# A change to a kernel

A Trainium2 kernel in Tile. Each change is traced through the code before it is run; then its result is given, and at the end why.

## The inputs

From the reference program:

~~~python
kernel_name = 'mk_prb_d1_jaxref_r4_ecfbfb'
def setup_inputs(seed: int=0):
    np.random.seed(seed)
    _w = jnp.asarray
    def _L0_attn_setup():
        import jax, jax.numpy as jnp
        import numpy as np
        DIM = 512
        HIDDEN = 704
        EPS = 1e-05
        key = jax.random.key(seed)
        ks = jax.random.split(key, 8)
        B, T = (4, 512)
        x = jax.random.normal(ks[0], (B, T, DIM), dtype=jnp.float32)
        Wk = jax.random.normal(ks[1], (HIDDEN, DIM), dtype=jnp.float32) / np.sqrt(DIM)
        Wr = jax.random.normal(ks[2], (HIDDEN, DIM), dtype=jnp.float32) / np.sqrt(DIM)
        Wv = jax.random.normal(ks[3], (DIM, HIDDEN), dtype=jnp.float32) / np.sqrt(HIDDEN)
        time_mix_k = jnp.ones((DIM,), dtype=jnp.float32)
        time_mix_r = jnp.ones((DIM,), dtype=jnp.float32)
        time_decay = jax.random.uniform(ks[4], (HIDDEN,), dtype=jnp.float32, minval=-0.1, maxval=-0.01)
        ln_gamma = jnp.ones((DIM,), dtype=jnp.float32)
        ln_beta = jnp.zeros((DIM,), dtype=jnp.float32)
        return {'x': x, 'time_mix_k': time_mix_k, 'time_mix_r': time_mix_r, 'Wk': Wk, 'Wr': Wr, 'Wv': Wv, 'time_decay': time_decay, 'ln_gamma': ln_gamma, 'ln_beta': ln_beta}
    _L0_attn_in = _L0_attn_setup()
    def _L0_ffn_setup():
        import jax, jax.numpy as jnp
        import numpy as np
        key = jax.random.key(seed)
        k1, k2, k3, k4, k5 = jax.random.split(key, 5)
        B, L, H, N = (2, 512, 512, 2048)
        x = jax.random.normal(k1, (B, L, H), dtype=jnp.float32)
        W0 = jax.random.normal(k2, (N, H), dtype=jnp.float32) * (1.0 / np.sqrt(H))
        bias0 = jax.random.normal(k3, (N,), dtype=jnp.float32) * 0.02
        W1 = jax.random.normal(k4, (H, N), dtype=jnp.float32) * (1.0 / np.sqrt(N))
        bias1 = jax.random.normal(k5, (H,), dtype=jnp.float32) * 0.02
        return {'x': x, 'W0': W0, 'bias0': bias0, 'W1': W1, 'bias1': bias1}
    _L0_ffn_in = _L0_ffn_setup()
    _d = {'L0_attn_x': _L0_attn_in['x'], 'L0_attn_time_mix_k': _L0_attn_in['time_mix_k'], 'L0_attn_time_mix_r': _L0_attn_in['time_mix_r'], 'L0_attn_Wk': _L0_attn_in['Wk'], 'L0_attn_Wr': _L0_attn_in['Wr'], 'L0_attn_Wv': _L0_attn_in['Wv'], 'L0_attn_time_decay': _L0_attn_in['time_decay'], 'L0_attn_ln_gamma': _L0_attn_in['ln_gamma'], 'L0_attn_ln_beta': _L0_attn_in['ln_beta'], 'L0_ffn_W0': _L0_ffn_in['W0'], 'L0_ffn_bias0': _L0_ffn_in['bias0'], 'L0_ffn_W1': _L0_ffn_in['W1'], 'L0_ffn_bias1': _L0_ffn_in['bias1']}
    _x0 = _d['L0_attn_x']
    _d['L0_attn_x'] = jax.random.normal(jax.random.fold_in(jax.random.key(seed), 1), (4, 1024, 512), dtype=_x0.dtype)
    del _x0
    return _d
~~~

## The kernel

This version passes the check below.

~~~python
from collections import defaultdict
from contextlib import ExitStack
from functools import partial
import concourse.bass as bass
import concourse.tile as tile
from concourse import mybir
from concourse.masks import make_identity
from concourse._compat import with_exitstack
F16 = mybir.dt.float16
F32 = mybir.dt.float32
F32R = mybir.dt.float32r
I32 = mybir.dt.int32
AF = mybir.ActivationFunctionType
ALU = mybir.AluOpType
P = 128
EPS = 1e-5
@with_exitstack
def time_mix_and_gelu_ffn(
    ctx: ExitStack,
    tc: tile.TileContext,
    x: bass.AP,
    mix_k: bass.AP,
    mix_r: bass.AP,
    wkT: bass.AP,
    wrT: bass.AP,
    wvT: bass.AP,
    decay: bass.AP,
    gamma: bass.AP,
    beta: bass.AP,
    w0T: bass.AP,
    bias0: bass.AP,
    w1T: bass.AP,
    bias1: bass.AP,
    out: bass.AP,
):
    nc = tc.nc
    B, T, C = x.shape
    HID = wkT.shape[1]
    N = w0T.shape[1]
    TB = 512
    NS = TB // P
    NC = C // P
    NN = N // P
    Q = 32
    S = 4096.0
    MASK = -4096
    NF = HID // P
    H0 = NF * P
    HF = P // 2
    assert HID - H0 == HF and TB == C
    blocks = [(b, t) for b in range(B) for t in range(0, T, TB)]
    LAST = len(blocks) - 1
    def pool(name, bufs, **kw):
        return ctx.enter_context(tc.tile_pool(name=name, bufs=bufs, **kw))
    wide = pool("wide", 1)
    const = pool("const", 1)
    ps_mm = pool("ps_mm", 4, space=bass.MemoryType.PSUM)
    ps_e = pool("ps_e", 4, space=bass.MemoryType.PSUM)
    dram = pool("dram", 1, space=bass.MemoryType.DRAM)
    def part(name, dtype=F32R, tag="q", bufs=48):
        return wide.tile([P, TB], dtype, tag=tag, name=name, bufs=bufs)
    def temp(name):
        return const.tile([P, TB], F32, tag="s", name=name, bufs=5)
    def small(shape, tag, name, bufs=2):
        return const.tile(shape, F32, tag=tag, name=name, bufs=bufs)
    def bank(name):
        return ps_mm.tile([P, TB], F32, tag="mm", name=name)
    def tokens_of(i, s):
        b, t0 = blocks[i]
        return b, slice(t0 + s * P, t0 + (s + 1) * P)
    def load_x(i, name, amid=lambda: None):
        xs = const.tile([P, NS, C], F32, tag="x", name=f"{name}_{i}")
        for s in range(NS):
            if s == NS // 2:
                amid()
            b, rows = tokens_of(i, s)
            nc.sync.dma_start(xs[:, s, :], x[b, rows, :])
        return xs
    FIRST = 3
    sources = (wkT, wrT)
    raw_w = {}
    def load_raw(kind, h):
        w = part(f"w{'kr'[kind]}_{h}", F32)
        raw_w[kind, h] = w.rearrange("p (c k) -> p c k", c=NC)
        src = sources[kind].rearrange("(c p) k -> p c k", p=P)
        nc.sync.dma_start(raw_w[kind, h], src[:, :, h * P : (h + 1) * P])
    x_now = load_x(0, "x", lambda: [load_raw(0, h) for h in range(FIRST)])
    ident = part("ident", F32)[:, :P]
    make_identity(nc, ident)
    nhalf = const.tile([P, NS], F32, name="nhalf")
    nc.vector.memset(nhalf, -0.5)
    eps_sb = const.tile([P, 1], F32, name="eps_sb")
    nc.vector.memset(eps_sb, EPS)
    mix_rows = part("mix_rows", F32)[: 2 * NC, :P]
    mix_sb = const.tile([P, 2 * NC], F32, name="mix_sb")
    rest_sb = const.tile([P, 2 * NC], F32, name="rest_sb")
    mk_sb, mr_sb = mix_sb[:, :NC], mix_sb[:, NC:]
    ND = NF + 1
    late_rows = part("late_rows", F32)[: ND + NN, :P]
    nc.vector.memset(late_rows[:, HF:], 0.0)
    late_sb = const.tile([P, ND + NN], F32, name="late_sb")
    w_sb, b0_sb = late_sb[:, :ND], late_sb[:, ND:]
    def rows_of(ap):
        return ap.rearrange("(c p) -> c p", p=P)
    nc.scalar.dma_start(mix_rows[:NC], rows_of(mix_k))
    nc.scalar.dma_start(mix_rows[NC:], rows_of(mix_r))
    nc.scalar.dma_start(late_rows[:NF], rows_of(decay[:H0]))
    nc.scalar.dma_start(late_rows[NF:ND, :HF], decay[H0:].rearrange("(c p) -> c p", p=HF))
    nc.scalar.dma_start(late_rows[ND:], rows_of(bias0))
    for h in range(FIRST, NF):
        load_raw(0, h)
    for h in range(NF):
        load_raw(1, h)
    raw_half = part("raw_half", F32).rearrange("p (two c k) -> p two c k", two=2, c=NC)
    for kind, src in enumerate(sources):
        nc.sync.dma_start(
            raw_half[:, kind], src.rearrange("(c p) k -> p c k", p=P)[:, :, H0:]
        )
    wv_sb = const.tile([P, NF + 1, C], F32, name="wv_sb")
    gamma_sb = const.tile([P, C], F32, name="gamma_sb")
    beta_sb = const.tile([P, C], F32, name="beta_sb")
    b1_sb = const.tile([P, C], F32, name="b1_sb")
    def load_late_constants():
        for h in range(NF):
            nc.sync.dma_start(wv_sb[:, h, :], wvT[h * P : (h + 1) * P, :])
        for half in range(2):
            nc.sync.dma_start(wv_sb[half * HF : (half + 1) * HF, NF, :], wvT[H0:, :])
        nc.sync.dma_start(gamma_sb, gamma.partition_broadcast(P))
        nc.sync.dma_start(beta_sb, beta.partition_broadcast(P))
        nc.sync.dma_start(b1_sb, bias1.partition_broadcast(P))
    def split(hi, lo, raw):
        nc.scalar.copy(hi, raw)
        nc.vector.tensor_sub(lo, raw, hi.bitcast(F32))
    G = TB // P
    w0 = {}
    w0_raw = {}
    def load_w0(g, c, **home):
        w0_raw[c, g] = raw = part(f"w0raw_{g}_{c}", F32, **home)
        nc.sync.dma_start(raw, w0T[c * P : (c + 1) * P, g * TB : (g + 1) * TB])
    def split_w0(g, c):
        w0[c, g] = part(f"w0h_{c}_{g}"), part(f"w0l_{c}_{g}")
        split(*w0[c, g], w0_raw.pop((c, g)))
    w1_dram = [dram.tile([P, 2, C], F32R, name=f"w1d_{n}") for n in range(NN)]
    w1_raw = {}
    stores = []
    def store_weights():
        while stores:
            nc.sync.dma_start(*stores.pop(0))
    def load_w1_raw(n):
        w1_raw[n] = part(f"w1raw_{n}", F32)
        nc.sync.dma_start(w1_raw[n], w1T[n * P : (n + 1) * P, :])
    def load_w1(i, n):
        if i == LAST and n >= NN - 2:
            parts = [part(f"w1_{i}_{n}_{p}") for p in range(2)]
            for p in range(2):
                nc.sync.dma_start(parts[p].bitcast(F32), w1_dram[n][:, p, :].bitcast(F32))
            return parts
        w1 = wide.tile([P, 2, C], F32R, tag="w1", name=f"w1_{i}_{n}", bufs=2)
        if i == 0:
            split(w1[:, 0, :], w1[:, 1, :], w1_raw.pop(n))
            stores.append((w1_dram[n].bitcast(F32), w1.bitcast(F32)))
        else:
            nc.sync.dma_start(w1.bitcast(F32), w1_dram[n].bitcast(F32))
        return [w1[:, p, :] for p in range(2)]
    kr_dram = {
        (kind, h): [dram.tile([P, TB], F32R, name=f"krd_{kind}_{h}_{p}") for p in range(3)]
        for kind in range(2)
        for h in range(NF)
    }
    half_w = [part(f"half_w_{kind}", tag="half", bufs=2) for kind in range(2)]
    half_w = [w.rearrange("p (c two k) -> p c two k", c=NC, two=2) for w in half_w]
    def truncated(raw, name):
        u = temp(name)
        nc.vector.tensor_scalar(u.bitcast(I32), raw.bitcast(I32), MASK, None, ALU.bitwise_and)
        return u
    def split_kr(kind, h):
        raw = raw_w.pop((kind, h)).rearrange("p c k -> p (c k)")
        name = f"{kind}_{h}"
        u = truncated(raw, f"wu_{name}")
        d = temp(f"wd_{name}")
        nc.vector.tensor_sub(d, raw, u)
        terms = [part(f"wt_{name}_{p}", tag="kr", bufs=6) for p in range(3)]
        nc.scalar.copy(terms[0], u)
        nc.scalar.activation(terms[1], d, AF.Copy, scale=S)
        nc.vector.scalar_tensor_tensor(terms[2], d, -S, u, ALU.mult, ALU.add)
        for p in range(3):
            stores.append((kr_dram[kind, h][p].bitcast(F32), terms[p].bitcast(F32)))
    def split_half():
        u = truncated(raw_half.rearrange("p two c k -> p (two c k)"), "half_u")
        u = u.rearrange("p (two c k) -> p two c k", two=2, c=NC)
        for kind in range(2):
            nc.scalar.copy(half_w[kind][:, :, 0, :], u[:, kind])
            nc.vector.tensor_sub(half_w[kind][:, :, 1, :], raw_half[:, kind], u[:, kind])
    def load_kr(j, kind, h):
        terms = [part(f"kr_{j}_{kind}_{h}_{p}", tag="kr", bufs=6) for p in range(3)]
        for p in range(3):
            nc.sync.dma_start(terms[p].bitcast(F32), kr_dram[kind, h][p].bitcast(F32))
        return [t.rearrange("p (c k) -> p c k", c=NC) for t in terms]
    def split_x(raw, name):
        u = truncated(raw, f"u{name}")
        h, l, m = (part(f"{p}{name}") for p in "hlm")
        nc.scalar.copy(h, u)
        nc.vector.tensor_sub(l, raw, u)
        nc.vector.scalar_tensor_tensor(m, l.bitcast(F32), -S, u, ALU.mult, ALU.add)
        return h, l, m
    xnT = const.tile([P, NC, TB + 1], F32, name="xnT")
    last = const.tile([P, NC, 1], F32, name="last")
    carry = const.tile([P, NF + 1], F32, name="carry")
    def rstd_of(var, name):
        n = var.shape[1]
        r = small([P, n], f"rstd{n}", name)
        nc.gpsimd.tensor_scalar_add(r, var, EPS)
        nc.gpsimd.tensor_tensor(r, r, nhalf[:, :n], ALU.pow)
        return r
    def stats_of(mv, s, src, name):
        st6 = small([P, 6], "st6", name)
        nc.vector.bn_stats(st6, src)
        nc.vector.bn_aggr(mv[:, s, :], st6)
    def normalize(dst, src, mean, rstd):
        nc.vector.tensor_scalar(dst, src, mean, rstd, ALU.subtract, ALU.mult)
    norm = {}
    def norm_stats(i, xs):
        mv = small([P, NS, 2], "mv", f"mvx_{i}")
        for s in range(NS):
            stats_of(mv, s, xs[:, s, :], f"stx_{i}_{s}")
        norm[i] = mv, rstd_of(mv[:, :, 1], f"rx_{i}")
    def norm_apply(i, xs):
        mv, rstd = norm.pop(i)
        for s in range(NS):
            normalize(xs[:, s, :], xs[:, s, :], mv[:, s, 0:1], rstd[:, s : s + 1])
    def transposed(xn, first=0, end=(P // Q) ** 2):
        src = xn.rearrange("p s (c i a) -> p s c i a", c=NC, a=Q)
        dst = xnT[:, :, 1:].rearrange("p c (s j b) -> p s c j b", s=NS, b=Q)
        for k in range(first, end):
            j, i = divmod(k, P // Q)
            nc.vector.transpose(
                dst[i * Q : (i + 1) * Q, :, :, j, :],
                src[j * Q : (j + 1) * Q, :, :, i, :],
            )
    x16s, xks, xrs = {}, {}, {}
    def mixed(i, c):
        t0 = blocks[i][1]
        now = xnT[:, c, 1:]
        if t0 > 0:
            nc.gpsimd.tensor_copy(xnT[:, c, 0:1], last[:, c, :])
        else:
            nc.vector.tensor_copy(xnT[:, c, 0:1], now[:, 0:2][:, 1:2])
        x16s[i, c] = const.tile([P, TB], F16, tag="x16", name=f"x16_{i}_{c}", bufs=4)
        nc.scalar.copy(x16s[i, c], now)
        if t0 + TB < T:
            nc.gpsimd.tensor_copy(last[:, c, :], xnT[:, c, TB : TB + 1])
        xx = temp(f"xx_{i}_{c}")
        nc.vector.tensor_sub(xx, xnT[:, c, :TB], now)
        if i == 1:
            dsts = part(f"xk_{i}_{c}", F32), part(f"xr_{i}_{c}", F32)
        else:
            dsts = temp(f"xk_{i}_{c}"), now
        for dst, m in zip(dsts, (mk_sb, mr_sb)):
            nc.vector.scalar_tensor_tensor(
                dst, xx, m[:, c : c + 1], now, ALU.mult, ALU.add
            )
        xks[i, c] = dsts[0] if i == 1 else split_x(dsts[0], f"k_{i}_{c}")
        xrs[i, c] = dsts[1]
    def split_xr(i, c):
        xrs[i, c] = split_x(xrs[i, c], f"r_{i}_{c}")
    def ffn_input(i):
        xf = [part(f"xf_{i}_{c}", tag="xf", bufs=4) for c in range(NC)]
        for c in range(NC):
            nc.scalar.copy(xf[c], x16s.pop((i, c)))
        return xf
    def product(dst, w, src, c):
        return nc.tensor.matmul(dst, w[:, c, :], src, start=(c == 0), stop=(c == NC - 1))
    def first_inputs(xs, behind):
        pts = [ps_e.tile([P, TB], F32, tag="pe", name=f"pt_0_{c}") for c in range(NC)]
        idle = bank("idle")
        tiny = bank("small")
        mix_t, late_t = tiny[:, : 2 * NC], tiny[:, 2 * NC : 2 * NC + ND + NN]
        mv = small([P, NS, 2], "mv", "mvx_0")
        dev = small([P, NS], f"rstd{NS}", "rx_0")
        rstds = {}
        for c in range(NC):
            xks[0, c] = part(f"xk_0_{c}", F32)
            xrs[0, c] = part(f"xr_0_{c}", F32)
        zeros = nc.const_aps.tensor(0.0, (P, P), F32)
        def busy(n):
            for _ in range(n):
                nc.tensor.matmul(idle[:, :P], zeros, zeros, start=True, stop=True)
        def stats(s):
            stats_of(mv, s, xs[:, s, :], f"stx_0_{s}")
            rstds[s] = rstd_of(mv[:, s, 1:], f"rx_0_{s}")
        def first_stats():
            sixes = [small([P, 6], "st6", f"stx_0_{s}") for s in range(2)]
            rstds[0] = dev[:, :1]
            nc.vector.bn_stats(sixes[0], xs[:, 0, :])
            nc.vector.bn_aggr(mv[:, 0, :], sixes[0])
            nc.scalar.activation(rstds[0], mv[:, 0, 1:], AF.Sqrt, bias=eps_sb)
            nc.vector.bn_stats(sixes[1], xs[:, 1, :])
            nc.vector.reciprocal(rstds[0], rstds[0])
            normalized(0, slice(0, P))
            normalized(0, slice(P, C))
            nc.vector.bn_aggr(mv[:, 1, :], sixes[1])
            rstds[1] = rstd_of(mv[:, 1, 1:], "rx_0_1")
        def normalized(s, cols=slice(0, C)):
            normalize(xs[:, s, cols], xs[:, s, cols], mv[:, s, 0:1], rstds[s])
        def turned(s):
            for c in range(NC):
                nc.tensor.transpose(
                    pts[c][:, s * P : (s + 1) * P], xs[:, s, c * P : (c + 1) * P], ident
                )
        def mixed_first(kind, c, a, b):
            src = pts[c]
            dst = (xks, xrs)[kind][0, c]
            scaled_x = dst if kind == 0 else temp(f"ar_0_{c}")
            j = kind * NC + c
            m = mix_sb[:, j : j + 1]
            scaled = nc.scalar.activation(
                scaled_x[:, a:b], src[:, a:b], AF.Identity, scale=rest_sb[:, j : j + 1]
            )
            def add(a, b, before):
                return nc.vector.scalar_tensor_tensor(
                    dst[:, a:b], src[:, before], m, scaled_x[:, a:b], ALU.mult, ALU.add
                )
            if a == 0:
                add(0, 1, slice(1, 2))
                a = 1
            return scaled, add(a, b, slice(a - 1, b - 1))
        def products(c, cols):
            for h, pk in enumerate(pks):
                product(pk[:, cols], raw_w[0, h], xks[0, c][:, cols], c)
        with tc.manual_schedule(
            engines={nc.scalar.engine, nc.vector.engine, nc.tensor.engine}
        ):
            nc.scalar.activation(dev[:, 1:2], eps_sb, AF.Sqrt)
            busy(10)
            nc.tensor.transpose(mix_t, mix_rows, ident[: 2 * NC, : 2 * NC])
            first_stats()
            nc.scalar.copy(mix_sb, mix_t)
            nc.scalar.activation(rest_sb, mix_t, AF.Identity, bias=1.0, scale=-1.0)
            turned(0)
            nc.tensor.transpose(late_t, late_rows, ident[: ND + NN, : ND + NN])
            busy(1)
            pks = [bank(f"pk_0_{h}") for h in range(FIRST)]
            for s in range(NS):
                cols = slice(s * P, (s + 1) * P)
                for c in range(NC):
                    if c == NC // 2 and s + 1 < NS:
                        normalized(s + 1)
                    mixed_first(0, c, cols.start, cols.stop)
                for c in range(NC):
                    if c == NC - 1 and s + 1 < NS:
                        turned(s + 1)
                    products(c, cols)
                if s == 0:
                    nc.scalar.copy(late_sb, late_t)
                    nc.scalar.activation(w_sb, w_sb, AF.Exp)
                    nc.scalar.activation(w_sb, w_sb, AF.Exp, scale=-1.0)
                if s + 2 < NS:
                    stats(s + 2)
            for c in range(NC):
                scaled, added = mixed_first(1, c, 0, TB)
        behind.enter_context(tc.issue_after(scaled.ins))
        behind.enter_context(tc.issue_after(added.ins))
        def first_x16s():
            for c, pt in enumerate(pts):
                x16s[0, c] = const.tile([P, TB], F16, tag="x16", name=f"x16_0_{c}", bufs=4)
                nc.scalar.copy(x16s[0, c], pt)
                nc.scalar.copy(last[:, c, :], pt[:, TB - 1 :])
        return first_x16s, pks
    gs, ghs, ks = {}, {}, {}
    def scanned(j, h, hw, dst, src):
        t0 = blocks[j][1]
        nc.vector.tensor_tensor_scan(
            dst[:hw],
            w_sb[:hw, h : h + 1].to_broadcast([hw, TB]),
            src[:hw],
            0.0 if t0 == 0 else carry[:hw, h : h + 1],
            ALU.mult,
            ALU.add,
        )
        if t0 + TB < T:
            nc.gpsimd.tensor_copy(carry[:hw, h : h + 1], dst[:hw, TB - 1 : TB])
    def state_tile(j, h):
        gs[j, h] = const.tile([P, TB], F32, tag="g", name=f"g_{j}_{h}", bufs=NF)
        return gs[j, h]
    def gated_half(j, st, r):
        def tokens(ap, odd):
            return ap.rearrange("p (s two t) -> p s two t", two=2, t=P)[:, :, odd, :]
        ghs[j] = const.tile([P, NS // 2, P], F32, tag="gh", name=f"gh_{j}")
        for odd in range(2):
            nc.vector.tensor_mul(
                ghs[j][odd * HF : (odd + 1) * HF], tokens(st[:HF], odd), tokens(r, odd)
            )
    def raw_k(j, h, pk=None):
        if pk is None:
            pk = bank(f"pk_{j}_{h}")
            for c in range(NC):
                product(pk, raw_w[0, h], xks[j, c], c)
        def after():
            rk = temp(f"rk_{j}_{h}")
            nc.scalar.activation(rk, pk, AF.Relu)
            scanned(j, h, P, state_tile(j, h), rk)
        return after
    def raw_r(j, h):
        pr = bank(f"pr_{j}_{h}")
        for c in range(NC):
            state["pr"] = product(pr, raw_w[1, h], xrs[j, c], c)
        def after():
            nc.vector.tensor_mul(gs[j, h], gs[j, h], pr)
        return after
    def raw_halves(j, sums):
        for c in range(NC):
            for q, sum_ in enumerate(sums):
                rows = slice(q * HF, (q + 1) * HF)
                for out_, kind, src in (
                    (sum_[:HF], 0, xks[j, c]),
                    (sum_[HF:], 1, xrs[j, c]),
                ):
                    nc.tensor.matmul(
                        out_,
                        raw_half[rows, kind, c, :],
                        src[rows],
                        start=(c == 0),
                        stop=(c == NC - 1),
                    )
        def after():
            both = temp(f"kr_{j}")
            nc.scalar.copy(both, sums[0])
            nc.vector.tensor_add(both, both, sums[1])
            rk, st = temp(f"rk_{j}_{NF}"), temp(f"st_{j}_{NF}")
            nc.scalar.activation(rk[:HF], both[:HF], AF.Relu)
            scanned(j, NF, HF, st, rk)
            gated_half(j, st, both[HF:])
        return after
    def three_pass(j, kind, h):
        xs = xks if kind == 0 else xrs
        w = ks.pop((j, kind, h))
        pa, pb = bank(f"pa_{j}_{kind}_{h}"), bank(f"pb_{j}_{kind}_{h}")
        for c in range(NC):
            for p in range(2):
                nc.tensor.matmul(
                    pa,
                    w[p][:, c, :],
                    xs[j, c][p],
                    start=(c == 0 and p == 0),
                    stop=(c == NC - 1 and p == 1),
                )
        for c in range(NC):
            product(pb, w[2], xs[j, c][2], c)
        def after():
            a, y = temp(f"a_{j}_{kind}_{h}"), temp(f"y_{j}_{kind}_{h}")
            nc.scalar.activation(a, pa, AF.Copy, scale=1.0 + 1.0 / S)
            nc.vector.scalar_tensor_tensor(y, pb, -1.0 / S, a, ALU.mult, ALU.add)
            if kind == 0:
                nc.scalar.activation(y, y, AF.Relu)
                scanned(j, h, P, state_tile(j, h), y)
            else:
                nc.vector.tensor_mul(gs[j, h], gs[j, h], y)
        return after
    def half_pass(j, kind):
        xs = xks if kind == 0 else xrs
        w = half_w[kind]
        pa = bank(f"ph_{j}_{kind}")
        for c in range(NC):
            for p in range(2):
                nc.tensor.matmul(
                    pa,
                    w[:, c].rearrange("p two k -> p (two k)"),
                    xs[j, c][p],
                    start=(c == 0 and p == 0),
                    stop=(c == NC - 1 and p == 1),
                )
        def after():
            a, y = temp(f"a_{j}_{kind}_{NF}"), temp(f"y_{j}_{kind}_{NF}")
            nc.scalar.copy(a[:HF], pa[HF:])
            nc.vector.tensor_add(y[:HF], pa[:HF], a[:HF])
            if kind == 0:
                nc.scalar.activation(y[:HF], y[:HF], AF.Relu)
                ks[j] = temp(f"st_{j}_{NF}")
                scanned(j, NF, HF, ks[j], y)
            else:
                gated_half(j, ks.pop(j), y[:HF])
        return after
    pos, zs, xres = {}, {}, {}
    def out_full(i, s):
        pos[s] = bank(f"po_{i}_{s}")
        for h in range(NF):
            nc.tensor.matmul(
                pos[s],
                gs[i, h][:, s * P : (s + 1) * P],
                wv_sb[:, h, :],
                start=(h == 0),
                stop=False,
            )
    def out_halves(i, pair):
        for s in pair:
            rows = slice(s % 2 * HF, (s % 2 + 1) * HF)
            for t in range(0, P, HF):
                nc.tensor.matmul(
                    pos[s][t : t + HF],
                    ghs[i][rows, s // 2, t : t + HF],
                    wv_sb[rows, NF, :],
                    start=False,
                    stop=True,
                )
    def residual(i, s):
        po = pos.pop(s)
        mv = small([P, 1, 2], "mv1", f"mvy_{i}_{s}", 4)
        stats_of(mv, 0, po, f"sty_{i}_{s}")
        rstd = rstd_of(mv[:, :, 1], f"ry_{i}_{s}")
        z = const.tile([P, C], F32, tag="z", name=f"z_{i}_{s}", bufs=NS)
        nc.vector.scalar_tensor_tensor(
            z, po, mv[:, 0, 0:1], gamma_sb, ALU.subtract, ALU.mult
        )
        zs[i, s] = z
        def rest():
            nc.vector.scalar_tensor_tensor(z, z, rstd, beta_sb, ALU.mult, ALU.add)
            nc.vector.tensor_add(z, z, xres[i][:, s, :])
        return rest
    def out_piece(i, s):
        out_full(i, s)
        if s % 2 == 0:
            return lambda: None
        pair = (s - 1, s)
        out_halves(i, pair)
        def after():
            rests = [residual(i, s) for s in pair]
            for rest in rests:
                rest()
        return after
    def rounded(i, s, sum_, cols=slice(0, C), base=None):
        e16 = const.tile([P, C], F16, tag="e16", name=f"e16_{i}_{s}_{cols.start}", bufs=4)
        e16 = e16[:, : cols.stop - cols.start]
        nc.vector.tensor_add(e16, sum_, (b1_sb if base is None else base)[:, cols])
        return e16
    def finish(i, s, e16, cols=slice(0, C), stores=1):
        z = zs[i, s]
        b, rows = tokens_of(i, s)
        nc.vector.tensor_add(z[:, cols], z[:, cols], e16)
        width = (cols.stop - cols.start) // stores
        for c0 in range(cols.start, cols.stop, width):
            cut = slice(c0, c0 + width)
            nc.sync.dma_start(out[b, rows, cut], z[:, cut])
    def up(i, n):
        pd = bank(f"pd_{i}_{n}")
        g, k = divmod(n, G)
        for c in range(NC):
            for p in range(2):
                nc.tensor.matmul(
                    pd,
                    w0[c, g][p][:, k * P : (k + 1) * P],
                    xf[c],
                    start=(c == 0 and p == 0),
                    stop=(c == NC - 1 and p == 1),
                )
        def after():
            d16 = const.tile([P, TB], F16, tag="d16", name=f"d16_{i}_{n}")
            nc.scalar.activation(d16, pd, AF.Gelu, bias=b0_sb[:, n : n + 1])
            if i == LAST and n >= NN - 2:
                d = part(f"d_{i}_{n}")
            else:
                d = part(f"d_{i}_{n}", tag="d", bufs=3)
            nc.scalar.copy(d, d16)
            return d
        return after
    def down(n, s, d, w1, first=0, end=NN, sum_=None, cols=slice(0, C)):
        for p in range(2):
            nc.tensor.matmul(
                pe[s] if sum_ is None else sum_,
                d[:, s * P : (s + 1) * P],
                w1[p][:, cols],
                start=(n == first and p == 0),
                stop=(n == end - 1 and p == 1),
            )
    def end_by_columns(s, chunks, base):
        first = NN - len(chunks)
        for half in range(2):
            cols = slice(half * C // 2, (half + 1) * C // 2)
            sum_ = bank(f"end_{s}_{half}")[:, : C // 2]
            for n, operands in chunks:
                down(n, s, *operands, first=first, sum_=sum_, cols=cols)
            finish(LAST, s, rounded(LAST, s, sum_, cols, base), cols)
    AHEAD = 2
    state = {}
    behind = ExitStack()
    first_x16s, pks = first_inputs(x_now, behind)
    for h in range(NF):
        raw_k(0, h, pks[h] if h < FIRST else None)()
        raw_r(0, h)()
    first_x16s()
    xf = ffn_input(0)
    with tc.issue_after(state["pr"].ins):
        sums = [ps_e.tile([P, TB], F32, tag="pe", name=f"pkr_0_{q}") for q in range(2)]
        raw_halves(0, sums)()
    for g in range(2):
        for c in range(NC):
            load_w0(g, c)
            split_w0(g, c)
    for n in range(AHEAD):
        load_w1_raw(n)
    load_late_constants()
    x_now = load_x(1, "x")
    waiting = [(up(0, n)(), load_w1(0, n)) for n in range(AHEAD)]
    norm_stats(1, x_now)
    norm_apply(1, x_now)
    transposed(x_now)
    for c in range(NC):
        load_w0(2, c)
        split_w0(2, c)
    behind.close()
    for n in range(AHEAD, AHEAD + 2):
        load_w1_raw(n)
    followers = []
    e16s = []
    with tc.manual_schedule(engines={nc.tensor.engine, nc.sync.engine}):
        for i in range(len(blocks)):
            j, j2 = i + 1, i + 2
            tail = 4 if i == LAST else 0
            by_columns = range(NS // 2, NS) if tail else ()
            pieces, bg, pre = {}, defaultdict(list), defaultdict(list)
            def put(n, fn, *args):
                bg[n].append(lambda: fn(*args))
            if i == 0:
                def first_res():
                    xres[0] = load_x(0, "xres")
                put(0, first_res)
            for s in range(NS):
                pieces[s] = [out_piece, i, s]
            if j <= LAST:
                if i == 0:
                    order = [(0, h) for h in range(NF)] + [(1, h) for h in range(NF)]
                    for k, (kind, h) in enumerate(order):
                        pieces[4 + k + kind] = [(raw_k, raw_r)[kind], j, h]
                        put(5 + k, split_kr, kind, h)
                    pieces[9] = [
                        lambda j: raw_halves(j, [bank(f"pkr_{j}_{q}") for q in range(2)]), j
                    ]
                    put(13, split_half)
                    for c in range(NC):
                        put(c, mixed, j, c)
                        put(4 + c, partial(load_w0, tag="kr", bufs=6), 3, c)
                        put(6 + c, split_w0, 3, c)
                else:
                    order = [(0, h) for h in range(NF)] + [(1, h) for h in range(NF)]
                    for k, (kind, h) in enumerate(order):
                        pieces[4 + k + 2 * kind] = [three_pass, j, kind, h]
                        def fetch(kind, h):
                            ks[j, kind, h] = load_kr(j, kind, h)
                        put((2, 3)[k] if k < 2 else 2 + k + 2 * (k > 6), fetch, kind, h)
                    pieces[9] = [half_pass, j, 0]
                    pieces[10] = [half_pass, j, 1]
                    for c in range(1, NC):
                        put(c - 1, mixed, j, c)
                    put(4, split_xr, j, 0)
                    put(8, split_xr, j, 1)
                    put(9, split_xr, j, 2)
                    put(9, split_xr, j, 3)
            if j2 <= LAST:
                def fetch_x():
                    state["x"] = load_x(j2, "x")
                put(5, fetch_x)
                put(6, lambda: norm_stats(j2, state["x"]))
                put(7, lambda: norm_apply(j2, state["x"]))
                for n, ks_ in enumerate((0, 5, 10, 16)[:-1]):
                    end = (5, 10, 16)[n]
                    put((8 if i == 0 else 10) + n, lambda a, b: transposed(state["x"], a, b), ks_, end)
                put(13, mixed, j2, 0)
            if j <= LAST:
                def fetch_res():
                    xres[j] = load_x(j, "xres")
                put(14, fetch_res)
            pe = [ps_e.tile([P, C], F32, tag="pe", name=f"pe_{i}_{s}") for s in range(NS)]
            for n in range(NN):
                ahead = n + AHEAD
                if ahead == NN and j <= LAST:
                    xf = ffn_input(j)
                nxt = (i, ahead) if ahead < NN else (j, ahead - NN)
                gelu = up(*nxt) if nxt[0] <= LAST else None
                for follow in followers:
                    follow()
                followers = []
                if gelu:
                    d = gelu()
                if n == 0:
                    for s, e16 in enumerate(e16s):
                        finish(i - 1, s, e16)
                    e16s = []
                if n < NN - tail:
                    operands = waiting.pop(0)
                    for s in range(NS):
                        down(n, s, *operands, end=NN - tail if s in by_columns else NN)
                if gelu:
                    waiting.append((d, load_w1(*nxt)))
                if n in pieces:
                    fn, *args = pieces[n]
                    followers.append(fn(*args))
                if i == 0 and n + 4 < NN:
                    load_w1_raw(n + 4)
                for fn in bg[n]:
                    fn()
                store_weights()
            if not tail:
                e16s = [rounded(i, s, pe[s]) for s in range(NS)]
    with tc.manual_schedule(engines={nc.tensor.engine, nc.vector.engine}):
        chunks = list(zip(range(NN - tail, NN), waiting))
        bases = {}
        for s in by_columns:
            bases[s] = temp(f"base_{s}")
            nc.vector.tensor_add(bases[s], pe[s], b1_sb)
        for s in range(NS):
            if s in by_columns:
                end_by_columns(s, chunks, bases[s])
            else:
                for n, operands in chunks:
                    down(n, s, *operands)
                finish(LAST, s, rounded(LAST, s, pe[s]), stores=2)
_TRANSPOSED = {"L0_attn_Wk", "L0_attn_Wr", "L0_attn_Wv", "L0_ffn_W0", "L0_ffn_W1"}
_INS = [
    "L0_attn_x",
    "L0_attn_time_mix_k",
    "L0_attn_time_mix_r",
    "L0_attn_Wk",
    "L0_attn_Wr",
    "L0_attn_Wv",
    "L0_attn_time_decay",
    "L0_attn_ln_gamma",
    "L0_attn_ln_beta",
    "L0_ffn_W0",
    "L0_ffn_bias0",
    "L0_ffn_W1",
    "L0_ffn_bias1",
]
def kernel(**inputs):
    import numpy as np
    import concourse.bacc as bacc
    from concourse.bass_utils import run_bass_kernel_spmd
    nc = bacc.Bacc("TRN2", target_bir_lowering=False, num_devices=1)
    arrays, args = {}, []
    for name in _INS:
        a = np.asarray(inputs[name])
        a = np.ascontiguousarray(a.T if name in _TRANSPOSED else a)
        arrays[f"in_{name}"] = a
        args.append(
            nc.dram_tensor(
                f"in_{name}", a.shape, mybir.dt.from_np(a.dtype), kind="ExternalInput"
            ).ap()
        )
    shape = inputs["L0_attn_x"].shape
    args.append(nc.dram_tensor("out", shape, F32, kind="ExternalOutput").ap())
    with tile.TileContext(nc) as tc:
        time_mix_and_gelu_ffn(tc, *args)
    r = run_bass_kernel_spmd(nc, [arrays], core_ids=[0])
    return r.results[0]["out"]
~~~

## The check

Each version is built for the chip and then run in the instruction-level simulator with its race detector on. The run must end, and the outputs must be finite and agree with the reference within bounds. A version can fail by a data race, a semaphore race, a deadlock, NaN or inf, wrong values, a read of memory that it has not written, or a refusal by the build. The simulator fills memory that was never written with NaN and refuses most reads of bytes that still belong to an earlier tile. Tile gives a tile its slot at its first write; tiles of one tag take their slots in the order in which the code first writes them, while other ready work may be reordered; a deadlock over slots is found when the kernel is built.

## Change 1, to the kernel above

~~~diff
--- before.py
+++ after.py
@@ -219,11 +219,13 @@
     def normalize(dst, src, mean, rstd):
         nc.vector.tensor_scalar(dst, src, mean, rstd, ALU.subtract, ALU.mult)
     norm = {}
-    def norm_stats(i, xs):
-        mv = small([P, NS, 2], "mv", f"mvx_{i}")
-        for s in range(NS):
-            stats_of(mv, s, xs[:, s, :], f"stx_{i}_{s}")
-        norm[i] = mv, rstd_of(mv[:, :, 1], f"rx_{i}")
+    def norm_stats(i, xs, *ss):
+        if 0 in ss:
+            norm[i] = small([P, NS, 2], "mv", f"mvx_{i}")
+        for s in ss:
+            stats_of(norm[i], s, xs[:, s, :], f"stx_{i}_{s}")
+        if NS - 1 in ss:
+            norm[i] = norm[i], rstd_of(norm[i][:, :, 1], f"rx_{i}")
     def norm_apply(i, xs):
         mv, rstd = norm.pop(i)
         for s in range(NS):
@@ -583,36 +585,60 @@
     state = {}
     behind = ExitStack()
     first_x16s, pks = first_inputs(x_now, behind)
-    for h in range(NF):
-        raw_k(0, h, pks[h] if h < FIRST else None)()
-        raw_r(0, h)()
-    first_x16s()
-    xf = ffn_input(0)
-    with tc.issue_after(state["pr"].ins):
-        sums = [ps_e.tile([P, TB], F32, tag="pe", name=f"pkr_0_{q}") for q in range(2)]
-        raw_halves(0, sums)()
     for g in range(2):
         for c in range(NC):
             load_w0(g, c)
-            split_w0(g, c)
+    x_now = load_x(1, "x")
     for n in range(AHEAD):
         load_w1_raw(n)
     load_late_constants()
-    x_now = load_x(1, "x")
-    waiting = [(up(0, n)(), load_w1(0, n)) for n in range(AHEAD)]
-    norm_stats(1, x_now)
-    norm_apply(1, x_now)
-    transposed(x_now)
     for c in range(NC):
         load_w0(2, c)
-        split_w0(2, c)
-    behind.close()
     for n in range(AHEAD, AHEAD + 2):
         load_w1_raw(n)
+    engines = {e.engine for e in (nc.tensor, nc.vector, nc.scalar, nc.sync)}
+    with tc.manual_schedule(engines=engines):
+        for h in range(FIRST):
+            raw_k(0, h, pks[h])()
+        first_x16s()
+        xf = ffn_input(0)
+        def split_w0s(g, *cs):
+            for c in cs:
+                split_w0(g, c)
+        def stats_1(*ss):
+            for s in ss:
+                norm_stats(1, x_now, s)
+        between = iter(
+            (
+                lambda: split_w0s(0, 0, 1),
+                lambda: (split_w0s(0, 2, 3), stats_1(0)),
+                lambda: stats_1(1, 2, 3),
+                lambda: split_w0s(1, 0, 1),
+                lambda: norm_apply(1, x_now),
+                lambda: (split_w0s(1, 2, 3), transposed(x_now, 0, 2)),
+                lambda: transposed(x_now, 2, 6),
+            )
+        )
+        for h in range(FIRST):
+            raw_r(0, h)()
+            next(between)()
+        for h in range(FIRST, NF):
+            for piece in (raw_k, raw_r):
+                piece(0, h)()
+                next(between)()
+        sums = [ps_e.tile([P, TB], F32, tag="pe", name=f"pkr_0_{q}") for q in range(2)]
+        follow = raw_halves(0, sums)
+        ups = [up(0, n) for n in range(AHEAD)]
+        w1s = [load_w1(0, n) for n in range(AHEAD)]
+        follow()
+        waiting = [(gelu(), w1) for gelu, w1 in zip(ups, w1s)]
+    behind.close()
     followers = []
     e16s = []
-    with tc.manual_schedule(engines={nc.tensor.engine, nc.sync.engine}):
-        for i in range(len(blocks)):
+    for i in range(len(blocks)):
+        with tc.manual_schedule(
+            engines=engines if i == 0 else {nc.tensor.engine, nc.sync.engine}
+        ):
             j, j2 = i + 1, i + 2
             tail = 4 if i == LAST else 0
             by_columns = range(NS // 2, NS) if tail else ()
@@ -622,6 +648,9 @@
             if i == 0:
                 def first_res():
                     xres[0] = load_x(0, "xres")
+                put(0, lambda: transposed(x_now, 6))
+                put(0, lambda: (split_w0(2, 0), split_w0(2, 1)))
+                put(1, lambda: (split_w0(2, 2), split_w0(2, 3)))
                 put(0, first_res)
             for s in range(NS):
                 pieces[s] = [out_piece, i, s]
@@ -658,7 +687,7 @@
                 def fetch_x():
                     state["x"] = load_x(j2, "x")
                 put(5, fetch_x)
-                put(6, lambda: norm_stats(j2, state["x"]))
+                put(6, lambda: norm_stats(j2, state["x"], *range(NS)))
                 put(7, lambda: norm_apply(j2, state["x"]))
                 for n, ks_ in enumerate((0, 5, 10, 16)[:-1]):
                     end = (5, 10, 16)[n]
@@ -688,7 +717,7 @@
                     operands = waiting.pop(0)
                     for s in range(NS):
                         down(n, s, *operands, end=NN - tail if s in by_columns else NN)
-                if gelu:
+                if gelu and i > 0:
                     waiting.append((d, load_w1(*nxt)))
                 if n in pieces:
                     fn, *args = pieces[n]
@@ -697,6 +726,8 @@
                     load_w1_raw(n + 4)
                 for fn in bg[n]:
                     fn()
+                if i == 0:
+                    waiting.append((d, load_w1(*nxt)))
                 store_weights()
             if not tail:
                 e16s = [rounded(i, s, pe[s]) for s in range(NS)]
~~~

### Trace

1. Hunks in order.
- `norm_stats` takes the token subtiles `*ss`; `mv` and rstd are kept in `norm[i]`.
- The prologue issues the loads first (w0raw groups 0-2, x block 1, w1raw 0-3). The block-0 products, splits, stats and transposes then run under `manual_schedule` for tensor, vector, scalar and sync.
- The main loop opens one manual schedule per block; block 0 now has all four engines, later blocks tensor and sync.
- Block 0 gains bg[0] (transposes 6..15, `split_w0` 2) and bg[1].
- The call at n=6 passes `range(NS)`.
- For i=0, `load_w1` moves behind the bg work.
- Touched: tags q (48), s (5), x (1), x16 (4), xf (4), w1 (2), kr (6), mm and pe banks, xnT.

2. Does `norm_stats` still build the same state? `stats_1(0)` stores the tile `mvx_1`. `stats_1(1, 2, 3)` fills subtiles 1..3, and at s=3 `norm[i] = norm[i], rstd_of(...)` makes the pair that `norm_apply` pops. The loop's call with `range(NS)` contains 0 and 3, so it does all of it. Sound.

3. Does `between` run out? NF = 704 // 128 = 5. `next` is called 3 times for h 0..2 and 2×2 times for h 3,4, which is 7, and the tuple holds 7. The stats (items 1, 2) precede `norm_apply` (item 4), then transposes 0..1, 2..5 and in bg[0] 6..15. `mixed(1, 0)` is put into bg[0] after the transposes. All of xnT is written before it is read.

4. Prologue q slots. Raw Wk 5, ident, mix, late 3, Wr 5, half 1, xk/xr 8, w0raw 12, w1raw 4: 38 tiles, so no load waits for a slot. With ident, mix and late released, 35 live. Each `split_w0` adds two and frees one: 43 after eight splits, 44 at peak. Within 48.

5. Prologue PSUM. `sums` takes two pe slots after `first_x16s()` has read pts. pks are read by the relus before the pr banks are needed. `up(0, 0)` and `up(0, 1)` read w0 group 0, split in items 0 and 1. `follow()` on scalar and vector needs only `raw_halves`. Nothing here waits on a later instruction of its own queue.

6. w1 slots at n=0. `load_w1(0, 2)` needs w1 tile 0 released, which includes its store, issued by `store_weights()` after it. Does that close a cycle? The store is on sync. Before it sync holds `load_w1_raw(4)` and the xres load. The xres load waits for the block-1 transposes, which vector has in bg[0] ahead of the moved `load_w1`. The move behind bg is what makes this order work. No cycle.

7. q in block 0, with w1raw now 3 live during bg. At n=8: raw_w 6 after `split_kr(0, 3)`, half 1, w0 24 + 6, xk/xr 8, w1raw 3 = 48. That just fits. At n=9 the count would be 49, but `pieces[9]`, the `raw_halves` of block 1, issues its matmuls before bg[9], and these are the last readers of the four xk tiles. It completes without later vector work, since the follower of `raw_k(1, 4)` came earlier in n=9. That drops the count to 45.

8. kr in block 0. At n=6 two w0raw and three new terms are live; the terms of n=5 were queued for storing by that trip's `store_weights()`. With w0raw 3_2 the tag reaches 6. The waits point backwards.

9. x16, now with scalar in written order. `x16s[i, c] = const.tile(..., tag="x16", bufs=4)` is first written by `nc.scalar.copy(x16s[i, c], now)`. Block 0's four are read by `ffn_input(0)` in the prologue and released. `put(c, mixed, j, c)` writes block 1's four at n=0..3, so all four slots are held by x16_1_0..3. Their only readers are the copies in `ffn_input(1)`, through `x16s.pop((i, c))`.

10. When is that call? `if ahead == NN and j <= LAST: xf = ffn_input(j)` with ahead = n + 2 and NN = 16: at n=14. What writes x16 before that? `put(13, mixed, j2, 0)` runs in bg[13] with j2 = 2, LAST = 7. It emits the scalar copy into x16_2_0, a ninth tile of the tag, which needs a block-1 tile released.

11. So the scalar copy of n=13 waits for a slot freed only by a scalar copy `nc.scalar.copy(xf[c], ...)` of n=14. In the earlier version the loop's manual schedule named only tensor and sync, so scalar could take the xf copies first; they need xf_0 freed, whose last reader is `up(0, 15)`, at n=13. Now `engines if i == 0` includes scalar, and the written order is held. Could another engine free the tile? x16_1_0 has no other reader, and its release needs that xf copy. A cycle on scalar alone follows.

12. Later blocks: `put(13, mixed, j2, 0)` has the same shape, but scalar is free there, as before. The remaining edits: `waiting.append` for i=0 at n=14 and 15 uses nxt = (1,0), (1,1), with `gelu` set, and the w1 DRAM tiles were stored long before. w0 group 2 is split at n=0,1 and first used by `up(0, 8)` at n=6. Both close.

13. Weighing. Races and values look sound, since Tile derives the waits and the arithmetic is unchanged. Slot exhaustion of q is met exactly at 48 without blocking. The x16 order in block 0 is a certain cycle if a manual schedule keeps scalar's written order, as its use for PE shows it is meant to. The forecast is a deadlock over slots, found as the kernel is built.

Verdict before the run: it deadlocks (chance of passing: 8 in 100).

### Result

The version deadlocked.

~~~text
DeadlockException: Deadlock detected!
Tile x16_2_0_1414 (needed by I-1415, InstTensorCopy from kernel.py::251) is waiting for a slot of tag 'x16' of pool 'const' (bufs=4); all of that tag's slots are held by x16_1_0_670, x16_1_1_726, x16_1_2_790, x16_1_3_836.
If the tiles on a line above must be live at the same time, raise bufs= for their tag or give some of them another tag.
  line 780, in kernel: with tile.TileContext(nc) as tc:
~~~

## Trying a fix

Steps 10 and 11 found this: `x16_2_0` comes from `put(13, mixed, j2, 0)`, and the holders `x16_1_0` to `x16_1_3` are freed only by `ffn_input(1)` at n=14. Block 0's `mixed` call must follow that call in scalar's written order; a fifth buffer would only spend SBUF.

~~~diff
--- before.py
+++ after.py
@@ -693,5 +693,5 @@
                     end = (5, 10, 16)[n]
                     put((8 if i == 0 else 10) + n, lambda a, b: transposed(state["x"], a, b), ks_, end)
-                put(13, mixed, j2, 0)
+                put(14 if i == 0 else 13, mixed, j2, 0)
             if j <= LAST:
                 def fetch_res():
~~~

At n=14 `ffn_input(1)` comes before the background work and needs only `up(0, 15)`, issued at n=13, to free the xf tiles. The x16 slots then free in written order. Tag q holds about 39 tiles there: 32 of w0, four xr and three new terms. `xks[2, 0]` is first needed in block 1. The main risk is a fault in block 0's last two trips or at the handover to block 1, which the deadlock hid; it seems small. Chance of passing: 85 in 100.

The patched version passed the check.

The run confirms that block 0 builds and ends correctly with the ninth x16 tile one trip later; it was not run on a chip. The patch cures the fault: in scalar's written order the first write of `x16_2_0` now follows the reads that free its slot. "a fifth buffer would only spend SBUF" is too strong: a fifth x16 slot would, by the count, free `x16_2_0` from the wait as well. No run tried it.

## Why change 1 failed

The deciding rule is that a manual schedule keeps a listed engine's written order, so a first write on that engine must not stand ahead of the same engine's read that frees its slot. It is read from the code; the message names the waiting tile, the instruction that needs it and the four holders, but not the reads that would free them.

In the passing kernel the loop's manual schedule named only tensor and sync, so scalar could take the xf copies first. Blocks after 0 keep that freedom and the 13.

On a chip. The build stops while the instructions are being ordered, so no program exists and nothing reaches a chip.

The trace in hindsight. The forecast was right, by the real cause. Steps 9 to 11 decided it.

Step 8 is false: "With w0raw 3_2 the tag reaches 6". In bg[6] `split_w0` of 3_0 was put before the load of 3_2, so a w0raw is released first. Two w0raw plus three new terms, less one, plus one, makes 5 live. Its conclusion is not changed.

The recounts of 48 at n=8, then 49 less four xk at n=9, hold. The patched version keeps the w1raw, w1 and kr order of steps 6 to 8, so its run closes those doubts too, the exact fit of q at 48 in step 7 included. Step 11 leaned on a guess about `manual_schedule`, which the message and the passing run support.

To carry over. When an engine is added to a manual schedule, for each tile tag it writes compare the written place of the first write of the tile that exceeds `bufs` with that of the last use of the tile it replaces; two places in one trip can differ too. If that use comes later on the same listed engine in the same manual schedule, and no other slot of the tag can come free first, the build deadlocks. Under the same condition on slots it also deadlocks if that use is on another engine but has to wait for work that the listed engine holds behind the first write, which is the cycle that step 6 looked for.
